# One hybrid layer: codebook mixing, sixteen-head attention and top-two expert networks

A Trainium2 kernel in raw Bass, and a series of changes to it. Each change is traced through the code, then its result is given.

The kernel keeps four batches of 1024 tokens by 128 features in `x` and works on them in eight blocks of 512 tokens. Each of the five engines runs its own program, and named semaphores order them; `Chain` also makes the vector engine wait for its own linked instructions through `dve_step`. A codebook and matrix-mixing stage is followed by an expert stage, an attention stage and a second expert stage. Attention handles four groups of four heads: `first_pass` writes scores into the two banks of `s1`, `maxima` reduces them, and the maxima are folded into `Q`. A second pass then writes scores into `big`, the scalar engine exponentiates them into `PB`, and `times_values` accumulates in `acc`, counted by `s2_done`, `exp_done` and `pv_done`.

## The inputs

The reference program's inputs, by name, type and shape:

~~~text
L0_attn_a_x: float32 [4, 1024, 128]
L0_attn_a_omega_proj_w: float32 [2016, 128]
L0_attn_a_omega_proj_b: float32 [2016]
L0_attn_a_omega_out_w: float32 [128, 64]
L0_attn_a_omega_out_b: float32 [128]
L0_attn_a_vq_proj_in_w: float32 [64, 128]
L0_attn_a_vq_proj_in_b: float32 [64]
L0_attn_a_vq_proj_out_w: float32 [128, 64]
L0_attn_a_vq_proj_out_b: float32 [128]
L0_attn_a_codebook: float32 [32, 64]
L0_attn_a_omega_mix: float32 []
L0_attn_a_vq_mix: float32 []
L0_attn_a_norm_w: float32 [128]
L0_attn_b_Wq: float32 [16, 8, 128]
L0_attn_b_bq: float32 [16, 8]
L0_attn_b_Wk: float32 [16, 8, 128]
L0_attn_b_bk: float32 [16, 8]
L0_attn_b_Wv: float32 [16, 8, 128]
L0_attn_b_bv: float32 [16, 8]
L0_attn_b_Wo: float32 [128, 128]
L0_attn_b_bo: float32 [128]
L0_ffn_router_w: float32 [8, 128]
L0_ffn_w1: float32 [8, 128, 256]
L0_ffn_w2: float32 [8, 256, 128]
~~~

## The kernel

This version passes the check below. Parts that the changes do not touch are left out, as marked.

~~~python
from contextlib import ExitStack
import concourse.bass as bass
from concourse import mybir
ALU = mybir.AluOpType
ACT = mybir.ActivationFunctionType
AX = mybir.AxisListType
F32 = mybir.dt.float32
F32R = mybir.dt.float32r
I32 = mybir.dt.int32
U32 = mybir.dt.uint32
P = 128
B, L, D = 4, 1024, 128
TPB = L // P
BLK = 512
NBLK = B * L // BLK
TPK = BLK // P
OD = 64
VD, VC = 64, 32
E, HID = 8, 256
CH = HID // P
H, DH = 16, 8
HG = 4
NG = H // HG
RB = 32
STEPS = 2 * TPB
BSTEPS = NG * STEPS
LN_EPS, RMS_EPS, NORM_EPS = 1e-5, 1e-6, 1e-12
RSQRT_MAGIC = 1597463007.0
OMEGA_HALF = OD * OD // 2
C_ID, C_NMQ, C_NMK, C_IOTA, C_ONE, C_END = 0, 128, 129, 130, 162, 163
def ds(start, n):
    return bass.ds(start, n)
class Chain:
    def __init__(self, eng, sem):
        self.eng, self.sem, self.n, self.base = eng, sem, 0, 0
    def __call__(self, ins):
        self.n += 1
        ins.then_inc(self.sem, 1)
        self.eng.wait_ge(self.sem, self.base + self.n)
    def enter(self, rounds_done, per_round):
        self.base, self.n0 = rounds_done * per_round, self.n
    def leave(self, rounds, per_round):
        assert self.n - self.n0 == per_round, (self.n - self.n0, per_round)
        self.base, self.n = 0, self.n0 + rounds * per_round
FFN_CHAIN = 23
ATT_CHAIN = 52
def hybrid_layer(nc, a, out):
    ctx = ExitStack()
    with ctx:
        def sb(name, shape, dt=F32):
            return ctx.enter_context(nc.sbuf_tensor(name, shape, dt))
        def ps(name, shape, dt=F32):
            return ctx.enter_context(nc.psum_tensor(name, shape, dt))
        def sem(name):
            return ctx.enter_context(nc.semaphore(name))
# ... lines 56 to 62 left out
        Q = sb("Q", [P, NG, L], F32R)
        PB = sb("PB", [P, 2, HG, BLK])
        SC = sb("SC", [P, 4096])
        VH = sb("VH", [P, 2048])
# ... lines 67 to 76 left out
        rwh = sb("rwh", [P, E], F32R)
        rwl = sb("rwl", [P, E], F32R)
        cst = sb("cst", [P, C_END])
        bqk = sb("bqk", [P, 2 * NG])
        nwb = sb("nwb", [P, D])
        cbb = sb("cbb", [P, D])
        small = sb("small", [P, 64])
        ones = sb("ones", [1, P])
        wexp = sb("wexp", [P, B * TPB * E])
        hb = sb("hb", [P, TPK, D])
        ident = cst[:, C_ID:C_ID + P]
        nmq, nmk = cst[:, C_NMQ:C_NMQ + 1], cst[:, C_NMK:C_NMK + 1]
        iota = cst[:, C_IOTA:C_ONE]
        one = cst[:, C_ONE:C_END].rearrange("p (a b c) -> p a b c", a=1, b=1)
        relu_b, sq_b = PB[:, 0], PB[:, 1]
        hTa = PB[:].rearrange("p a j n -> p (a j n)")
        w_om = SC[:]
        ob = SC[:, 0:1024].rearrange("p (t c) -> p t c", c=P)
        oT2 = SC[:, 1024:2048]
        MX = SC[:, 2048:2560].rearrange("p (t c) -> p t c", c=P)
        accS = SC[:, 2560:3072]
        qf = SC[:, 3072:4096].rearrange("p (u n) -> p u n", u=2)
        tA = SC[:, 0:1024].rearrange("p (u n) -> p u n", u=2)
        sqA = SC[:, 1024:1536]
        Vst = VH[:, 0:1024]
        hf = VH[:, 1024:2048].rearrange("p (u n) -> p u n", u=2)
        w1f = VH[:]
        wqf = Vg[:].rearrange("p a t j r -> p (a t j r)")[:, 0:2 * NG * P]
        st = sb("st", [P, TPK, 6])
        mv = sb("mv", [P, TPK, 2])
        ve = sb("ve", [P, TPK])
        rs = sb("rs", [P, TPK])
        nt = sb("nt", [P, TPK])
        ssq = sb("ssq", [P, NBLK * TPK])
        ve2 = sb("ve2", [P, TPK])
        rs2 = sb("rs2", [P, TPK])
# ... lines 113 to 146 left out
        vqT = sb("vqT", [VD, B])
        vnT = sb("vnT", [VD, B])
        cnT = sb("cnT", [VD, VC])
        ssn = sb("ssn", [VC, 2])
        rsn = sb("rsn", [VC, 2])
        ntn = sb("ntn", [VC, 2])
        sc4 = sb("sc4", [B, VC])
        m84 = sb("m84", [B, 8])
        ix4 = sb("ix4", [B, 8], U32)
        if4 = sb("if4", [B, 1])
        oh = sb("oh", [B, VC])
        ohT = sb("ohT", [VC, B])
        pad = sb("pad", [1, 1])
        bvc = sb("bvc", [P, 1])
        mix = small[:, 0:1]
        vqm = small[:, 1:2]
        big = ps("big", [P, 4, BLK])
        s1 = ps("s1", [P, 2, BLK])
        acc = ps("acc", [P, BLK])
        misc = ps("misc", [P, BLK])
        S = {n: sem(n) for n in (
            "x0_loaded", "x1_loaded", "x2_loaded", "x3_loaded", "cst_loaded", "w1_loaded", "w2_loaded",
            "wom_loaded", "vq_loaded", "attw_loaded", "wqk_loaded", "ub_loaded", "bu_loaded",
            "dve_step", "h_ready", "lnt_done", "ht_ready", "hlo_ready",
            "w1_split", "rw_split", "wqk_split", "km_zeroed", "pool_zeroed", "fills_done",
            "hm_ready", "vqp_done", "par_done", "par_taken", "ubt_done", "nn_ready", "om_done", "om_taken",
# ... lines 173 to 181 left out
        G_ = S.__getitem__
        x_loaded = [G_(f"x{b}_loaded") for b in range(B)]
        block = ctx.enter_context(nc.Block())
        def ln_count(kind, n):
            return NBLK * kind + n + 1
        @block.sync
        def _(sp):
            xv = a["x"].rearrange("b (p i) d -> p b (i d)", p=P)
            for b in range(B):
                sp.dma_start(x[:, b * L:(b + 1) * L], xv[:, b, :]).then_inc(x_loaded[b], 16)
                if b == 0:
                    sp.dma_start(cst[:], a["cst"]).then_inc(G_("cst_loaded"), 16)
            sp.dma_start(w1f.rearrange("p (e h) -> p e h", e=E),
                         a["w1"].rearrange("e d h -> d e h")).then_inc(G_("w1_loaded"), 16)
            sp.dma_start(w_om, a["w_om"]).then_inc(G_("wom_loaded"), 16)
            for dst, src in ((Wout, a["woutT"]), (wpi, a["wpiT"]), (wpo, a["wpoT"]), (code, a["cb"]),
                             (row[0:1, 0, :], a["bpo"]), (row[0:1, 1, :], a["bout"]), (row[0:1, 2, :], a["bo"]),
                             (bpc[:], a["bpi"].rearrange("a n -> n a")), (bpb, a["bpi"].broadcast_to([B, VD])),
                             (mix, a["mix"].broadcast_to([P, 1])), (vqm, a["vqm"].broadcast_to([P, 1])),
                             (nwb[:], a["nw"].broadcast_to([P, D])), (bvc[:], a["bv"].rearrange("a n -> n a"))):
                sp.dma_start(dst, src).then_inc(G_("vq_loaded"), 16)
            for dst, src in ((wqf[:, 0:NG * P], a["wqs"]), (wqf[:, NG * P:2 * NG * P], a["wks"]),
                             (rwf[:], a["rwT"])):
                sp.dma_start(dst, src).then_inc(G_("wqk_loaded"), 16)
            for dst, src in ((wvT[:], a["wvT"]), (woT[:], a["woT"]), (bqk[:, 0:NG], a["bqs"]),
                             (bqk[:, NG:2 * NG], a["bks"])):
                sp.dma_start(dst, src).then_inc(G_("attw_loaded"), 16)
            sp.dma_start(w2s[:], a["w2"].rearrange("e (c h) d -> h (e c) d", c=CH)).then_inc(G_("w2_loaded"), 16)
            for hv in range(2):
                if hv == 0:
                    sp.wait_ge(G_("w1_split"), 2)
                else:
                    sp.wait_ge(G_("ub_loaded"), 16 * B)
                sp.dma_start(VH[32:32 + B, :], a["b_om"][:, hv * OMEGA_HALF:(hv + 1) * OMEGA_HALF]
                             .broadcast_to([B, OMEGA_HALF])).then_inc(G_("bu_loaded"), 16)
                sp.wait_ge(G_("par_taken"), 4 * (hv + 1))
                for b in range(B):
                    sp.dma_start(Ub[hv * 32:(hv + 1) * 32, b, :],
                                 VH[b:b + 1, :].rearrange("o (i j) -> o i j", j=OD)
                                 ).then_inc(G_("ub_loaded"), 16)
            def spread_keys(done, g):
                for half in range(2):
                    sp.wait_ge(G_("qk_split"), 4 * done + 3 + half)
                    for j in range(HG):
                        sp.dma_start(Km[RB * j:RB * (j + 1), g, j, half * BLK:(half + 1) * BLK].bitcast(F32),
                                     Kst[RB * j:RB * (j + 1), :].bitcast(F32)).then_inc(G_("km_stored"), 16)
            sp.wait_ge(G_("km_zeroed"), 1)
            spread_keys(0, 0)
            spread_keys(1, 1)
            with sp.Fori(0, B - 1) as b:
                for g in range(NG):
                    spread_keys(4 * b + g + 2, (g + 2) % NG)
            spread_keys(4 * (B - 1) + 2, 2)
            spread_keys(4 * (B - 1) + 3, 3)
            ov = out.rearrange("b (p u i) d -> p b u (i d)", p=P, u=2)
            with sp.Fori(0, B) as b:
                for u in range(2):
                    sp.wait_ge(G_("comb_done"), E * (NBLK + 2 * b + u + 1))
                    sp.dma_start(ov[:, ds(b, 1), u, :], x[:, ds(b * L + u * BLK, BLK)]
                                 .rearrange("p (o n) -> p o n", o=1)).then_inc(G_("out_stored"), 16)
            sp.wait_ge(G_("out_stored"), 16 * NBLK)
        @block.gpsimd
        def _(pl):
            pl.memset(ones[0:1, :], 1.0).then_inc(G_("fills_done"), 1)
            pl.wait_ge(G_("cst_loaded"), 16)
            pl.wait_ge(G_("w1_loaded"), 16)
            pl.tensor_copy(w1h[:], w1f).then_inc(G_("w1_split"), 1)
            pl.wait_ge(G_("w1_split"), 1)
            pl.tensor_tensor(w1l[:], w1f, w1h[:].bitcast(F32), ALU.subtract).then_inc(G_("w1_split"), 1)
            pl.wait_ge(G_("wqk_loaded"), 48)
            pl.tensor_copy(rwh[:], rwf[:]).then_inc(G_("rw_split"), 1)
            pl.wait_ge(G_("rw_split"), 1)
            pl.tensor_tensor(rwl[:], rwf[:], rwh[:].bitcast(F32), ALU.subtract).then_inc(G_("rw_split"), 1)
            for g in range(NG):
                ins = pl.memset(Km[:, g].bitcast(F32), 0.0)
            ins.then_inc(G_("km_zeroed"), 1)
            def residual_add(n):
                pl.wait_ge(G_("t_ready"), n + 1)
                pl.tensor_tensor(x[:, n * BLK:(n + 1) * BLK], x[:, n * BLK:(n + 1) * BLK], tA[:, n % 2, :],
                                 ALU.add).then_inc(G_("x1_ready"), 1)
            for n in range(NBLK):
                residual_add(n)
            def low_part(kind, n):
                m = NBLK * (kind - 1) + n + 1
                pl.wait_ge(G_("ht_ready"), ln_count(kind, n))
                pl.tensor_tensor(hTl[:, ds((n % 4) * BLK, BLK)], hf_block(n), hTh[:, ds((n % 4) * BLK, BLK)]
                                 .bitcast(F32), ALU.subtract).then_inc(G_("hlo_ready"), 1)
                return m
            def hf_block(n):
                return VH[:, ds(1024 + (n % 2) * BLK, BLK)]
# ... lines 272 to 278 left out
            pl.wait_ge(G_("wqk_split"), 4)
            pl.memset(Vg[:], 0.0).then_inc(G_("pool_zeroed"), 1)
            pl.memset(MX, 0.0).then_inc(G_("mx_zeroed"), 1)
            pl.wait_ge(G_("pool_zeroed"), 1)
            pl.memset(Vg[:, :, :, :, DH:DH + 1], 1.0).then_inc(G_("pool_zeroed"), 1)
            with pl.Fori(2, NBLK) as n:
                low_part(1, n)
            def bias_block(n):
                pl.wait_ge(G_("h_ready"), ln_count(2, n))
                xb = x[:, ds(n * BLK, BLK)].rearrange("p (t c) -> p t c", c=D)
                pl.tensor_tensor(xb, xb, cbb[:].rearrange("p (o c) -> p o c", o=1).broadcast_to([P, TPK, D]),
                                 ALU.add).then_inc(G_("x_biased"), 1)
            def group_values(g):
                v = Vst.rearrange("p (t h d) -> p t h d", t=TPB, d=DH)[:, :, HG * g:HG * (g + 1), :]
                pl.tensor_tensor(Vg[:, g % 2, :, :, 0:DH], v, one.broadcast_to([P, TPB, HG, DH]), ALU.mult).then_inc(G_("vg_ready"), 1)
            low_part(2, 0)
            low_part(2, 1)
            pl.wait_ge(G_("v_stored"), 2)
            pl.wait_ge(G_("pool_zeroed"), 2)
            group_values(0)
            pl.wait_ge(G_("cbb_ready"), 1)
            bias_block(0)
            bias_block(1)
            def attention_batch(b, last):
                group_values(1)
                if not last:
                    for u in range(2):
                        low_part(2, 2 * b + 2 + u)
                        bias_block(2 * b + 2 + u)
                for g in (2, 3):
                    pl.wait_ge(G_("pv_done"), BSTEPS * b + STEPS * (g - 1))
                    group_values(g)
                if not last:
                    pl.wait_ge(G_("v_stored"), 2 * b + 4)
                    pl.wait_ge(G_("pv_done"), BSTEPS * b + STEPS * 3)
                    group_values(0)
                pl.wait_ge(G_("pv_done"), BSTEPS * b + BSTEPS)
            with pl.Fori(0, B - 1) as b:
                attention_batch(b, False)
            attention_batch(B - 1, True)
            low_part(3, 0)
            with pl.Fori(1, NBLK) as n:
                low_part(3, n)
        @block.scalar
        def _(act):
            for n in range(NBLK):
                act.wait_ge(G_("lnt_done"), ln_count(0, n))
                act.activation(hTa[:, n * BLK:(n + 1) * BLK], misc[:], ACT.Copy,
                               accum_out=hsum[:, n:n + 1]).then_inc(G_("ht_ready"), 1)
            for n in range(NBLK):
                act.wait_ge(G_("a2_done"), n + 1)
                if n:
                    act.wait_ge(G_("a2_sq"), n)
                for i in range(TPK):
                    ins = act.activation(sqA[:, i * D:(i + 1) * D], big[:, n % 4, i * P:(i + 1) * P], ACT.Square,
                                         accum_out=ssq[:, n * TPK + i:n * TPK + i + 1])
                ins.then_inc(G_("a2_sq"), 1)
            def ht_out(kind, n, guard=None):
                act.wait_ge(G_("lnt_done"), ln_count(kind, n))
                if guard is not None:
                    act.wait_ge(*guard)
                act.activation(VH[:, ds(1024 + (n % 2) * BLK, BLK)], misc[:], ACT.Copy)
                act.activation(hTh[:, ds((n % 4) * BLK, BLK)], misc[:], ACT.Copy).then_inc(G_("ht_ready"), 1)
            def lo_free(kind, n):
                return G_("hlo_ready"), NBLK * (kind - 1) + n - 1
            def experts_block(f, n, last):
                N = NBLK * f + n
# ... lines 346 to 365 left out
            def n_is(n, v):
                return isinstance(n, int) and n == v
# ... lines 368 to 380 left out
            def proj_out(count, task, g):
                u = task % 2
                act.wait_ge(G_("qkp_done"), count + task + 1)
                if not (isinstance(count, int) and count + task < 1):
                    act.wait_ge(G_("qk_split"), count + task)
                bias = bqs[:, g:g + 1] if task < 2 else bqk[:, NG + g:NG + g + 1]
                scale = DH ** -0.5 if task < 2 else 1.0
                act.activation(qf[:, u, :], misc[:], ACT.Identity, bias=bias, scale=scale)
                act.activation(tr[:], misc[:], ACT.Identity, bias=bias, scale=scale
                               ).then_inc(G_("qkp_taken"), 1)
            def v_out(count, r):
                act.wait_ge(G_("v_done"), count + r + 1)
                act.activation(Vst[:, r * BLK:(r + 1) * BLK], misc[:], ACT.Copy).then_inc(G_("v_stored"), 1)
            bqs = small[:, 8:8 + NG]
            act.wait_ge(G_("attw_loaded"), 64)
            act.activation(bqs, bqk[:, 0:NG], ACT.Copy, scale=DH ** -0.5).then_inc(G_("cb_ready"), 1)
            act.wait_ge(G_("cb_ready"), 1)
            ht_out(2, 0)
# ... lines 399 to 405 left out
            def attention_batch(b, last):
                for k in range(BSTEPS):
                    g, kk = divmod(k, STEPS)
                    for p in range(2):
                        act.wait_ge(G_("s2_done"), 2 * BSTEPS * b + 2 * k + p + 1)
                        if p == 0 and k >= 2:
                            act.wait_ge(G_("pv_done"), BSTEPS * b + k - 1)
                        act.activation(PB[:, k % 2, 2 * p:2 * p + 2, :], big[:, 2 * p:2 * p + 2, :], ACT.Exp
                                       ).then_inc(G_("exp_done"), 1)
                    if kk in (0, 8) and k > 0:
                        acc_out(b, k // 8 - 1)
                    if kk in (4, 5, 6, 7) and not (last and g >= 2):
                        proj_out(4 * (4 * b + g + 2), kk - 4, (g + 2) % NG)
                    if not last and g == 3 and kk in (9, 10):
                        if kk == 9:
                            act.wait_ge(G_("vg_ready"), 4 * b + 4)
                        v_out(2 * b + 2, kk - 9)
                    if not last and g in (0, 1) and kk == 12:
# ... lines 424 to 429 left out
            def acc_out(b, i):
                act.wait_ge(G_("pv_done"), BSTEPS * b + 8 * (i + 1))
                if i > 0:
                    act.wait_ge(G_("ot_done"), 8 * b + i)
                act.activation(accS, acc[:], ACT.Copy).then_inc(G_("acc_stored"), 1)
# ... lines 435 to 439 left out
        def _(dve):
            link = Chain(dve, G_("dve_step"))
            def rsqrt(v, y, t):
                yi = y.bitcast(I32)
                link(dve.tensor_scalar(yi, v.bitcast(I32), 1, None, ALU.arith_shift_right))
                link(dve.tensor_scalar(yi, yi, -1.0, RSQRT_MAGIC, ALU.mult, ALU.add))
                for _ in range(3):
                    link(dve.tensor_tensor(t, y, y, ALU.mult))
                    link(dve.scalar_tensor_tensor(out=t, in0=t, scalar=-0.5, in1=v, op0=ALU.mult, op1=ALU.mult))
                    link(dve.scalar_tensor_tensor(out=y, in0=t, scalar=1.5, in1=y, op0=ALU.add, op1=ALU.mult))
            def ln_stats(n):
                for i in range(TPK):
                    ins = dve.bn_stats(st[:, i, :], x[:, ds(n * BLK + i * D, D)])
                link(ins)
                dve.memset(pad[:], 0.0)
                for i in range(TPK):
                    ins = dve.bn_aggr(mv[:, i, :], st[:, i, :])
                link(ins)
                link(dve.tensor_scalar(ve[:], mv[:, :, 1], LN_EPS, None, ALU.add))
            def ln_norm(kind, n, first=False):
                if not first:
                    dve.wait_ge(G_("lnt_done"), ln_count(kind, n) - 1)
                for i in range(TPK):
                    ins = dve.tensor_scalar(hb[:, i, :], x[:, ds(n * BLK + i * D, D)], mv[:, i, 0:1],
                                            rs[:, i:i + 1], ALU.subtract, ALU.mult)
                ins.then_inc(G_("h_ready"), 1)
            def layer_norm(kind, n, first=False):
                ln_stats(n)
                rsqrt(ve[:], rs[:], nt[:])
                ln_norm(kind, n, first)
            for n in range(NBLK):
                if n % 2 == 0:
                    dve.wait_ge(x_loaded[n // 2], 16)
                layer_norm(0, n, first=(n == 0))
            dve.wait_ge(G_("ht_ready"), NBLK)
            dve.wait_ge(G_("cst_loaded"), 16)
            dve.wait_ge(G_("vq_loaded"), 13 * 16)
            hs2 = hsum[:].rearrange("p (b u) -> p b u", u=2)
            link(dve.tensor_tensor(hm[:], hs2[:, :, 0], hs2[:, :, 1], ALU.add))
            dve.tensor_scalar(hm[:], hm[:], 1.0 / L, None, ALU.mult).then_inc(G_("hm_ready"), 1)
            for c in range(8):
                if c % 4 == 0:
# ... lines 482 to 496 left out
            dve.tensor_scalar(coden, code, rsn[:, 0:1], None, ALU.mult)
            dve.tensor_scalar(v4n[:], v4[:], rsn[0:B, 1:2], None, ALU.mult).then_inc(G_("cn_ready"), 1)
            dve.wait_ge(G_("cnt_done"), 1)
            dve.tensor_copy(cnT[:], s1[0:VD, 1, 0:VC])
            dve.tensor_copy(vnT[:], s1[0:VD, 1, VC:VC + B]).then_inc(G_("cnt_taken"), 1)
            dve.wait_ge(G_("vsc_done"), 1)
            link(dve.tensor_copy(sc4[:], s1[0:B, 1, 64:64 + VC]))
            link(dve.max(m84[:], sc4[:]))
            link(dve.max_index(ix4[:], m84[:], sc4[:]))
            link(dve.tensor_copy(if4[:], ix4[:, 0:1]))
            dve.tensor_scalar(oh[:], iota[0:B, :], if4[:, 0:1], None, ALU.is_equal).then_inc(G_("oh_ready"), 1)
            dve.wait_ge(G_("oht_done"), 1)
            dve.tensor_copy(ohT[:], s1[0:VC, 1, 128:128 + B]).then_inc(G_("oht_taken"), 1)
            dve.wait_ge(G_("code_done"), 1)
            link(dve.tensor_tensor(vqT[:], s1[0:VD, 1, 160:160 + B], vT[:], ALU.subtract))
# ... lines 512 to 514 left out
            def over_b(ap):
                return ap.broadcast_to([ap.shape[0], B, D])
            link(dve.tensor_tensor(crow, s1[0:1, 0, :].rearrange("p (b d) -> p b d", b=B),
                                   over_b(row[0:1, 0:1, :]), ALU.add))
            dve.scalar_tensor_tensor(out=crow, in0=crow, scalar=vqm[0:1, :], in1=over_b(row[0:1, 3:4, :]),
                                     op0=ALU.mult, op1=ALU.add).then_inc(G_("crow_ready"), 1)
            link(dve.tensor_scalar(Wouth, Wout, 0.5, None, ALU.mult))
            dve.wait_ge(G_("ubt_done"), 1)
            dve.tensor_tensor(Nn[:], misc[0:OD, 0:B * OD].rearrange("p (b j) -> p b j", b=B), Ub,
                              ALU.subtract).then_inc(G_("nn_ready"), 1)
            for s in range(3):
# ... lines 526 to 528 left out
                if s == 0:
                    dve.scalar_tensor_tensor(out=y, in0=z, scalar=1.0 / 6.0, in1=over_b(Wouth.rearrange(
                        "p (o d) -> p o d", o=1)), op0=ALU.mult, op1=ALU.add).then_inc(G_("om_taken"), 1)
                elif s == 1:
                    dve.tensor_tensor(y, z, over_b(Wout.rearrange("p (o d) -> p o d", o=1)), ALU.add
# ... lines 534 to 538 left out
            dve.scalar_tensor_tensor(out=Mg[0:OD], in0=Mg[0:OD], scalar=mix[0:OD, :], in1=over_b(idb[0:OD]),
                                     op0=ALU.mult, op1=ALU.add).then_inc(G_("mg_ready"), 1)
            dve.wait_ge(G_("cbr_done"), 1)
            dve.tensor_tensor(cbrow, s1[0:1, 1, 256:256 + D], row[0:1, 2, :], ALU.add
# ... lines 543 to 545 left out
            for n in range(NBLK):
                dve.wait_ge(G_("a2_sq"), n + 1)
                link(dve.tensor_scalar(ve2[:], ssq[:, n * TPK:(n + 1) * TPK], 1.0 / D, RMS_EPS, ALU.mult, ALU.add))
                rsqrt(ve2[:], rs2[:], nt[:])
# ... lines 550 to 556 left out
            def n_is(n, v):
                return isinstance(n, int) and n == v
            def add_expert(f, n, e):
                N = NBLK * f + n
                dve.wait_ge(G_("y_done"), E * N + e + 1)
                if not (f == 0 and n_is(n, 0) and e == 0):
                    dve.wait_ge(G_("comb_done"), E * N + e)
                for i in range(TPK):
                    xt = x[:, ds(n * BLK + i * D, D)]
                    ins = dve.scalar_tensor_tensor(out=xt, in0=big[:, 2 + e % 2, i * D:(i + 1) * D],
                                                   scalar=wexp[:, ds((n * TPK + i) * E + e, 1)], in1=xt,
                                                   op0=ALU.mult, op1=ALU.add)
                ins.then_inc(G_("comb_done"), 1)
            def top_two(N):
                dve.wait_ge(G_("lg_done"), N + 1)
                dve.tensor_copy(lg[:], s1[:, 1, 0:TPK * E].rearrange("p (t e) -> p t e", e=E)
                                ).then_inc(G_("lg_taken"), 1)
                dve.wait_ge(G_("lg_taken"), N + 1)
                dve.memset(pad[:], 0.0)
                for i in range(TPK):
                    ins = dve.max(m8[:, i, :], lg[:, i, :])
                link(ins)
                dve.tensor_tensor(dd[:], m8[:, :, 1], m8[:, :, 0], ALU.subtract).then_inc(G_("d_ready"), 1)
                for i in range(TPK):
                    ins = dve.max_index(ix[:, i, :], m8[:, i, :], lg[:, i, :])
                link(ins)
                link(dve.tensor_copy(ixf[:], ix[:, :, 0:2]))
            def expert_weights(N, n):
                dve.wait_ge(G_("ed_ready"), N + 1)
                link(dve.tensor_scalar(eds[:], ed[:], 1.0, None, ALU.add))
                link(dve.reciprocal(pr[:, 0, :], eds[:]))
# ... lines 588 to 598 left out
            def experts_block(f, n, last):
                N = NBLK * f + n
                for e in range(E):
# ... lines 602 to 604 left out
                    rl = relu_b[:, (CH * e) % 4, :]
                    dve.tensor_tensor(sq_b[:, 2 * (e % 2), :], rl, rl, ALU.mult).then_inc(G_("sqv_done"), 1)
                    if e == 0 and not n_is(n, 0):
                        add_expert(f, n - 1, E - 1)
# ... lines 609 to 623 left out
            def experts(f):
                if f == 0:
                    dve.wait_ge(G_("x1_ready"), 1)
                layer_norm(2 * f + 1, 0)
                experts_block(f, 0, False)
                with dve.Fori(1, NBLK - 1) as n:
                    link.enter(n - 1, FFN_CHAIN)
                    experts_block(f, n, False)
                    link.leave(NBLK - 2, FFN_CHAIN)
                experts_block(f, NBLK - 1, True)
                add_expert(f, NBLK - 1, E - 1)
            experts(0)
            def split_out(count, task, g):
                dve.wait_ge(G_("qkp_taken"), count + task + 1)
                u = task % 2
                if task < 2:
                    dst, mask = Q[:, g, u * BLK:(u + 1) * BLK], nmq
                else:
                    dst, mask = Kst[:], nmk
                    if not (isinstance(count, int) and count + task == 2):
                        dve.wait_ge(G_("km_stored"), km_before(count, task))
                dve.scalar_tensor_tensor(out=dst, in0=tr[:].bitcast(F32), scalar=mask, in1=qf[:, u, :],
                                         op0=ALU.mult, op1=ALU.add).then_inc(G_("qk_split"), 1)
            def km_before(count, task):
                return count * 32 + (task - 2) * 64
            def maxima(count, kk):
                for i in range(4):
                    t, j, th = kk // 2, 2 * (kk % 2) + i // 2, i % 2
                    dve.wait_ge(G_("s1_done"), count + 4 * kk + i + 1)
                    dve.reduce_max(mxp[:, t, j, th:th + 1], s1[:, th, :], AX.X).then_inc(G_("max_done"), 1)
            def minus_max(count, half):
                dve.wait_ge(G_("max_done"), count + 32 * (half + 1))
                mh = MX.rearrange("p t (j r) -> p t j r", r=RB)
                link(dve.tensor_reduce(nm[:], mxp[:, 4 * half:4 * half + 4], AX.X, ALU.max, negate=True))
                link(dve.tensor_copy(mh[:, :, :, 24].bitcast(F32R), nm[:]))
                dve.tensor_tensor(mh[:, :, :, 25], nm[:], mh[:, :, :, 24], ALU.subtract
                                  ).then_inc(G_("mx_ready"), 1)
            def shift_queries(count, g, half):
                dve.wait_ge(G_("mxt_done"), count + half + 1)
                qh = Q[:, g, half * BLK:(half + 1) * BLK]
                dve.tensor_tensor(qh, misc[:], qh.bitcast(F32), ALU.add).then_inc(G_("q_shifted"), 1)
            def normalise(b, i):
                g, u = i // 2, i % 2
                dve.wait_ge(G_("ot_done"), 8 * b + i + 1)
                o4 = misc[:].rearrange("p (t j r) -> p t j r", t=TPK, r=RB)
                link(dve.reciprocal(rc[:], o4[:, :, :, DH]))
                dst = ob[:, TPK * u:TPK * (u + 1), HG * DH * g:HG * DH * (g + 1)]
                dve.tensor_tensor(dst.rearrange("p t (j d) -> p t j d", d=DH), o4[:, :, :, 0:DH],
                                  rc[:].rearrange("p t (j o) -> p t j o", o=1).broadcast_to([P, TPK, HG, DH]),
                                  ALU.mult).then_inc(G_("o_normed"), 1)
            layer_norm(2, 0)
            layer_norm(2, 1)
# ... lines 676 to 729 left out
        def _(pe):
            def ln_transpose(kind, n):
                pe.wait_ge(G_("h_ready"), ln_count(kind, n))
                for i in range(TPK):
                    ins = pe.transpose(misc[:, i * P:(i + 1) * P], hb[:, i, :], ident)
                ins.then_inc(G_("lnt_done"), 1)
# ... lines 736 to 755 left out
            pe.wait_ge(G_("oh_ready"), 1)
            pe.transpose(s1[0:VC, 1, 128:128 + B], oh[:], ident[0:B, 0:B]).then_inc(G_("oht_done"), 1)
            pe.wait_ge(G_("oht_taken"), 1)
            pe.matmul(s1[0:VD, 1, 160:160 + B], code, ohT[:], start=True, stop=True).then_inc(G_("code_done"), 1)
# ... lines 760 to 780 left out
            pe.wait_ge(G_("fills_done"), 1)
            pe.matmul(s1[:, 0, 0:D], ones[0:1, :], cbrow, start=True, stop=True).then_inc(G_("cbb_done"), 1)
            pe.wait_ge(G_("mg_ready"), 1)
            for n in range(NBLK):
                if n >= 4:
                    pe.wait_ge(G_("t_ready"), n - 3)
                for i in range(TPK):
                    T = n * TPK + i
# ... lines 789 to 793 left out
            def n_is(n, v):
                return isinstance(n, int) and n == v
            def three(dst, wh, wl, hoff, width=BLK):
                hh, hl = hTh[:, ds(hoff, width)], hTl[:, ds(hoff, width)]
                pe.matmul(dst, wh, hh, start=True, stop=False)
                pe.matmul(dst, wl, hh, start=False, stop=False)
                return pe.matmul(dst, wh, hl, start=False, stop=True)
            def expert_out(N, e):
                pe.wait_ge(G_("sqv_done"), E * N + e + 1)
                pe.wait_ge(G_("sqa_done"), E * N + e + 1)
                if not (n_is(N, 0) and e < 2):
                    pe.wait_ge(G_("comb_done"), E * N + e - 1)
                for i in range(TPK):
                    for c in range(CH):
                        ins = pe.matmul(big[:, 2 + e % 2, i * D:(i + 1) * D],
                                        sq_b[:, 2 * (e % 2) + c, i * P:(i + 1) * P], w2s[:, CH * e + c, :],
                                        start=(c == 0), stop=(c == CH - 1))
                ins.then_inc(G_("y_done"), 1)
            def experts_block(f, n, last):
                N = NBLK * f + n
# ... lines 814 to 816 left out
                for e in range(E):
# ... lines 818 to 821 left out
                    for c in range(CH):
# ... lines 823 to 825 left out
                        w = slice(q * P, (q + 1) * P)
                        three(big[:, q % 2, :], w1h[:, w], w1l[:, w], hoff).then_inc(G_("hid_done"), 1)
                    if e == 0 and not n_is(n, 0):
                        expert_out(N - 1, E - 1)
# ... lines 830 to 851 left out
            def project(count, task, g, b):
                wh, wl = ((wqh, wql), (wkh, wkl))[task // 2]
                three(misc[:], wh[:, g, :], wl[:, g, :], (b % 2) * 2 * BLK + (task % 2) * BLK
                      ).then_inc(G_("qkp_done"), 1)
            def values(r):
                for i in range(TPK):
                    ins = pe.matmul(misc[:, i * P:(i + 1) * P], hf[:, r, i * P:(i + 1) * P], wvT[:],
                                    start=True, stop=True)
                ins.then_inc(G_("v_done"), 1)
            def first_pass(count, g, kk, i):
                t, j, th = kk // 2, 2 * (kk % 2) + i // 2, i % 2
                if not (isinstance(count, int) and count == 0 and kk == 0 and i < 2):
                    pe.wait_ge(G_("max_done"), count + 4 * kk + i - 1)
                pe.matmul(s1[:, th, :], Q[:, g, t * P:(t + 1) * P], Km[:, g, j, th * BLK:(th + 1) * BLK],
                          start=True, stop=True).then_inc(G_("s1_done"), 1)
            def turn_maxima(count, half):
                pe.wait_ge(G_("mx_ready"), count + half + 1)
                for i in range(TPK):
                    ins = pe.transpose(misc[:, i * P:(i + 1) * P], MX[:, i, :], ident)
                ins.then_inc(G_("mxt_done"), 1)
            def turn_output(b, i):
                pe.wait_ge(G_("acc_stored"), 8 * b + i + 1)
                for t in range(TPK):
                    ins = pe.transpose(misc[:, t * P:(t + 1) * P], accS[:, t * P:(t + 1) * P], ident)
                ins.then_inc(G_("ot_done"), 1)
            def group_ready(done, g):
                pe.wait_ge(G_("qk_split"), 4 * done + 4)
                pe.wait_ge(G_("km_stored"), 128 * done + 128)
# ... lines 880 to 888 left out
                project(0, t, 0, 0)
            pe.wait_ge(G_("qkp_taken"), 4)
            values(0)
            pe.wait_ge(G_("v_stored"), 1)
            values(1)
            pe.wait_ge(G_("v_stored"), 2)
            for t in range(4):
                if t:
                    pe.wait_ge(G_("qkp_taken"), 4 + t)
                project(4, t, 1, 0)
            group_ready(0, 0)
            for kk in range(STEPS):
                for i in range(4):
                    first_pass(0, 0, kk, i)
                if kk == 9:
                    pe.wait_ge(G_("qkp_taken"), 8)
                    turn_maxima(0, 0)
            pe.wait_ge(G_("q_shifted"), 1)
            def attention_batch(b, last):
                prev = None
                for k in range(BSTEPS):
                    g, kk = divmod(k, STEPS)
                    Gn = 4 * b + g
                    more = not (last and g == 3)
                    u, t = divmod(kk, TPB)
                    def second_pass(j):
                        ins = pe.matmul(big[:, j, :], Km[:, g, j, t * P:(t + 1) * P], Q[:, g, u * BLK:(u + 1) * BLK],
                                        start=True, stop=True)
                        if j % 2:
                            ins.then_inc(G_("s2_done"), 1)
                    if kk == 0:
                        pe.wait_ge(G_("q_shifted"), 2 * Gn + 1)
                        if more:
                            group_ready(Gn + 1, (g + 1) % NG)
                    if kk == 8:
                        pe.wait_ge(G_("q_shifted"), 2 * Gn + 2)
                    for p in range(2):
                        if more:
                            first_pass(64 * (Gn + 1), (g + 1) % NG, kk, p)
                        if k > 0:
                            pe.wait_ge(G_("exp_done"), 2 * BSTEPS * b + 2 * k + p - 1)
                        second_pass(2 * p)
                        second_pass(2 * p + 1)
# ... lines 932 to 944 left out
                        task = (values, (kk - 9,), "v_stored", 2 * b + 3 + kk - 9)
                    if kk == 11 and more:
                        task = (turn_maxima, (2 * (Gn + 1), 0), "q_shifted", 2 * (Gn + 1) + 1)
                    if kk == 12 and g < 2 and not last:
                        task = (ln_transpose, (2, 2 * b + 2 + g), "ht_ready", ln_count(2, 2 * b + 2 + g))
                    if kk == 13:
                        task = (turn_output, (b, 2 * g), "o_normed", 8 * b + 2 * g + 1)
                    if task:
                        if prev is not None:
                            pe.wait_ge(*prev)
                        task[0](*task[1])
                        prev = (G_(task[2]), task[3])
                    if k > 0:
                        times_values(b, k - 1)
                times_values(b, BSTEPS - 1)
                pe.wait_ge(*prev)
                turn_output(b, 7)
                pe.wait_ge(G_("o_normed"), 8 * b + 8)
                for r in range(2):
                    if r:
                        pe.wait_ge(G_("obt_stored"), 2 * b + 1)
                    for t in range(TPK):
                        ins = pe.transpose(misc[:, t * P:(t + 1) * P], ob[:, TPK * r + t, :], ident)
                    ins.then_inc(G_("obt_done"), 1)
                pe.wait_ge(G_("obt_stored"), 2 * b + 2)
                for r in range(2):
                    if r:
                        pe.wait_ge(G_("x_added"), 2 * b + 1)
                    for t in range(TPK):
                        c = (TPK * r + t) * P
                        ins = pe.matmul(misc[:, t * P:(t + 1) * P], oT2[:, c:c + P], woT[:], start=True, stop=True)
                    ins.then_inc(G_("wo_done"), 1)
                pe.wait_ge(G_("x_added"), 2 * b + 2)
            def times_values(b, k):
                g, kk = divmod(k, STEPS)
                t = kk % TPB
                pe.wait_ge(G_("exp_done"), 2 * BSTEPS * b + 2 * k + 2)
                if kk == 0:
                    pe.wait_ge(G_("vg_ready"), 4 * b + g + 1)
                if t == 0 and k > 0:
                    pe.wait_ge(G_("acc_stored"), 8 * b + k // 8)
                for j in range(HG):
                    ins = pe.matmul(acc[RB * j:RB * (j + 1), :], Vg[:, g % 2, t, j, :], PB[:, k % 2, j, :],
                                    start=(t == 0), stop=(t == TPB - 1))
                ins.then_inc(G_("pv_done"), 1)
            with pe.Fori(0, B - 1) as b:
                attention_batch(b, False)
            attention_batch(B - 1, True)
            experts(1)
def kernel(**inputs):
# ... lines 995 to 1004 left out
    def stacked(w):
        o = np.zeros((D, NG, HG, RB), np.float32)
        t = w.reshape(NG, HG, DH, D).transpose(3, 0, 1, 2)
        for k in range(3):
            o[:, :, :, k * DH:(k + 1) * DH] = t
        return o.reshape(D, NG * P)
    def stacked_bias(v, one):
        o = np.zeros((NG, HG, RB), np.float32)
        for k in range(3):
            o[:, :, k * DH:(k + 1) * DH] = v.reshape(NG, HG, DH)
        o[:, :, 3 * DH:3 * DH + 2] = one
        return o.reshape(NG, P).T
    cst = np.zeros((P, C_END), np.float32)
    cst[:, :P] = np.eye(P)
    rows = np.arange(P) % RB
    cst[:, C_NMQ] = np.where((rows >= 2 * DH) & (rows < 3 * DH), -1.0, 0.0)
    cst[:, C_NMK] = np.where((rows >= DH) & (rows < 2 * DH), -1.0, 0.0)
    cst[:, C_IOTA:C_ONE] = np.arange(VC)
    cst[:, C_ONE] = 1.0
    arrays = {
        "x": g[pa + "x"], "cst": cst, "w_om": wom, "b_om": bom,
        "woutT": g[pa + "omega_out_w"].T, "bout": g[pa + "omega_out_b"].reshape(1, D),
        "wpiT": g[pa + "vq_proj_in_w"].T, "bpi": g[pa + "vq_proj_in_b"].reshape(1, VD),
        "wpoT": g[pa + "vq_proj_out_w"].T, "bpo": g[pa + "vq_proj_out_b"].reshape(1, D),
        "cb": g[pa + "codebook"], "mix": g[pa + "omega_mix"].reshape(1, 1),
        "vqm": g[pa + "vq_mix"].reshape(1, 1), "nw": g[pa + "norm_w"].reshape(1, D),
        "wqs": stacked(g[pb + "Wq"]), "wks": stacked(g[pb + "Wk"]),
        "bqs": stacked_bias(g[pb + "bq"], 0.0), "bks": stacked_bias(g[pb + "bk"], 1.0),
        "wvT": g[pb + "Wv"].reshape(H * DH, D).T, "bv": g[pb + "bv"].reshape(1, H * DH),
        "woT": g[pb + "Wo"].T, "bo": g[pb + "bo"].reshape(1, D),
        "rwT": g[pf + "router_w"].T, "w1": g[pf + "w1"], "w2": g[pf + "w2"],
# ... lines 1036 to 1038 left out
    for name, v in arrays.items():
        v = np.ascontiguousarray(v)
        feeds[f"in_{name}"] = v
        aps[name] = nc.dram_tensor(f"in_{name}", v.shape, mybir.dt.from_np(v.dtype), kind="ExternalInput").ap()
    res = nc.dram_tensor("out_0", (B, L, D), F32, kind="ExternalOutput").ap()
# ... lines 1044 to 1047 left out
~~~

## The check

Each version is built for the chip and then run in the instruction-level simulator with its race detector on. The run must end, and the outputs must be finite and agree with the reference within bounds. A version can fail by a data race (a PSUM bank conflict among them), a semaphore race, a deadlock, NaN or inf, wrong values, a read of memory that it has not written, or a refusal by the build. The simulator fills memory that was never written with NaN and refuses most reads of bytes that still belong to an earlier tile.

## Change 1, to the kernel above

~~~diff
--- before.py
+++ after.py
@@ -954,8 +954,9 @@
                             pe.wait_ge(*prev)
                         task[0](*task[1])
                         prev = (G_(task[2]), task[3])
-                    if k > 0:
-                        times_values(b, k - 1)
+                    if more:
+                        first_pass(2 * STEPS * (Gn + 1), (g + 1) % NG, kk, 0)
+                        first_pass(2 * STEPS * (Gn + 1), (g + 1) % NG, kk, 1)
                 times_values(b, BSTEPS - 1)
                 pe.wait_ge(*prev)
                 turn_output(b, 7)
@@ -978,7 +979,7 @@
             def times_values(b, k):
                 g, kk = divmod(k, STEPS)
                 t = kk % TPB
-                pe.wait_ge(G_("exp_done"), 2 * BSTEPS * b + 2 * k + 2)
+                pe.wait_ge(G_("exp_done"), HG * (BSTEPS * b + k + 1))
                 if kk == 0:
                     pe.wait_ge(G_("vg_ready"), 4 * b + g + 1)
                 if t == 0 and k > 0:
~~~

In `attention_batch`, the change replaces the per-step `times_values(b, k - 1)` with two further `first_pass` calls when `more` holds, and makes `times_values` wait for `HG` counts of `exp_done` per step. Two things are to be checked: whether `pv_done` and `exp_done` reach every count that is waited for, and whether the `first_pass` calls issue each `s1` product that `maxima` expects exactly once.

`times_values` raises `pv_done` once per call. After the diff it is called once per batch, by `times_values(b, BSTEPS - 1)` behind the 64 steps. The scalar engine waits at `k = 2` for `pv_done` 1, so `exp_done` stops at 4, and the tensor engine at `k = 3` waits for 5. That circle never opens, but step 0 comes before it.

In step 0 of the first batch `Gn` is 0. The loop over `p` calls `first_pass(64 * (Gn + 1), (g + 1) % NG, kk, p)` for `i` 0 and 1, and the second call waits for `max_done` 64. The added pair issues `i` 0 and 1 again with the count `2 * STEPS * (Gn + 1)`, which is 32. Its waits for 31 and 32 already hold.

The added `i = 0` matmul writes `s1[:, 0, :]`. `maxima` takes four products per step, so the left-out lines ahead of the added pair must issue `i` 2 and 3. Its `i = 2` reduction waits for `s1_done` 67, which that `i = 2` matmul brings, reads that same bank and raises `max_done` to 67. A wait for 31 says nothing about it. TensorE can write the PSUM bank while VectorE reads it, which is a data race.

Verdict: it fails with a data race.

Result: the version failed with a data race.

~~~text
PsumBankConflict: PSUM bank conflict (core 0): DVE READ(s1) and the earlier PE WRITE(s1) both use PSUM bank 4, partitions 0-31, and nothing orders them: the earlier instruction is PE instruction #1234 and engine DVE is only synchronized with PE instructions through #1232. Two engines may not access one 2048-byte PSUM bank within the same 32-partition quadrant at the same time, reads included and whether or not their bytes overlap (here partitions 0-127 on PE and 0-127 on DVE): the bank is one single-ported RAM per partition and the hardware does not arbitrate. On trn2 the NEFF runs to completion and NRT reports TRAINIUM_NC_ERROR_TYPE_PSUM_COLLISION (NRT_EXEC_COMPLETED_WITH_ERR, code 1004), a colliding read can return corrupted data and a colliding Activation or DVE write is mostly dropped; measured for every pairing of a PE write, an Activation read or write and a DVE read or write in one block, clean across quadrants and across banks. Order the two with a semaphore wait, or put them on different banks. (neuron-cc's scheduler fences such pairs, in a pass concourse does not run; Tile serializes the accesses to each PSUM bank.)
[cut]
~~~

## Change 2, to the kernel above

~~~diff
--- before.py
+++ after.py
@@ -451,7 +451,6 @@
                 for i in range(TPK):
                     ins = dve.bn_stats(st[:, i, :], x[:, ds(n * BLK + i * D, D)])
                 link(ins)
-                dve.memset(pad[:], 0.0)
                 for i in range(TPK):
                     ins = dve.bn_aggr(mv[:, i, :], st[:, i, :])
                 link(ins)
@@ -572,7 +571,6 @@
                 dve.tensor_copy(lg[:], s1[:, 1, 0:TPK * E].rearrange("p (t e) -> p t e", e=E)
                                 ).then_inc(G_("lg_taken"), 1)
                 dve.wait_ge(G_("lg_taken"), N + 1)
-                dve.memset(pad[:], 0.0)
                 for i in range(TPK):
                     ins = dve.max(m8[:, i, :], lg[:, i, :])
                 link(ins)
~~~

The change removes the `pad` memset between `bn_stats` and `bn_aggr` in `ln_stats`, and the one before `dve.max` in `top_two`. Two things are to be checked: whether the `dve_step` wait in `link` orders all four `bn_stats` writes of `st` before `bn_aggr` reads them, and whether the `lg_taken` wait orders the write of `lg` before `dve.max` reads it.

In `ln_stats` four `bn_stats` calls write `st[:, 0, :]` to `st[:, 3, :]`, and the fourth goes through `link`. `Chain.__call__` attaches `ins.then_inc(self.sem, 1)` to it and waits for that count ahead of the first `bn_aggr`. VectorE's queue is strict FIFO and an attached increment fires on completion, so the fourth call's count stands for all four writes. `ln_norm` rests on the same fact, with four writes of `hb` under one `h_ready`.

The memset of `pad` carried no increment, so the `dve_step` counts and `FFN_CHAIN` stay as they were. The Trainium skill, "VectorE: DVE Perf Modes", gives a semaphore or one intervening DVE op as each removing a stale same-engine read. The semaphore is still there.

In `top_two` one `tensor_copy` writes `lg` and raises `lg_taken` by 1, and `dve.wait_ge(G_("lg_taken"), N + 1)` stands between it and `dve.max`. Count `N + 1` needs the copy of block `N`, so all four `dve.max` calls read finished values.

Verdict: it passes the check.

Result: the version passed the check.

## Change 3, to the kernel above

~~~diff
--- before.py
+++ after.py
@@ -243,7 +243,6 @@
         @block.gpsimd
         def _(pl):
             pl.memset(ones[0:1, :], 1.0).then_inc(G_("fills_done"), 1)
-            pl.wait_ge(G_("cst_loaded"), 16)
             pl.wait_ge(G_("w1_loaded"), 16)
             pl.tensor_copy(w1h[:], w1f).then_inc(G_("w1_split"), 1)
             pl.wait_ge(G_("w1_split"), 1)
~~~

The change removes the GpSimd engine's wait on `cst_loaded` at the start of its program. Two things are to be checked: whether the waits that remain order the load of `cst` before `group_values` reads `one`, and whether every GpSimd instruction ahead of `group_values` is independent of `cst`.

`group_values(0)` is the first call that reads `one`, which is column 162 of `cst`. Ahead of it `low_part(2, 0)` waits for `ht_ready` at `ln_count(2, 0)`, which is 17. The scalar engine raises that count in `ht_out(2, 0)` after `lnt_done` 17, the tensor engine raises `lnt_done` in `ln_transpose` after `h_ready` 17, and the vector engine raises `h_ready` in `layer_norm(2, 0)`.

The vector engine's program has `dve.wait_ge(G_("cst_loaded"), 16)` behind its first eight layer norms and ahead of the rest. Its 17th `h_ready` therefore follows the full 16 of the load. Through these four engines the load is ordered before `group_values` reads `one`.

The instructions that follow the removed line use `w1f`, `w1h`, `w1l`, `rwf`, `rwh`, `rwl` and `Km`. The reads of loaded data keep `pl.wait_ge(G_("w1_loaded"), 16)` and `pl.wait_ge(G_("wqk_loaded"), 48)`. `residual_add` uses `x` and `tA`, `low_part` uses `VH`, `hTh` and `hTl`, and the later memsets fill `Vg` and `MX`. Each of these operands lies outside `cst`, so starting them earlier needs nothing from that load.

Verdict: it passes the check.

Result: the version passed the check.

## Change 4, on top of change 2

~~~diff
--- before.py
+++ after.py
@@ -27,7 +27,7 @@
 LN_EPS, RMS_EPS, NORM_EPS = 1e-5, 1e-6, 1e-12
 RSQRT_MAGIC = 1597463007.0
 OMEGA_HALF = OD * OD // 2
-C_ID, C_NMQ, C_NMK, C_IOTA, C_ONE, C_END = 0, 128, 129, 130, 162, 163
+C_ID, C_NMQ, C_NMK, C_IOTA, C_END = 0, 128, 129, 130, 162
 def ds(start, n):
     return bass.ds(start, n)
 class Chain:
@@ -86,8 +86,7 @@
         hb = sb("hb", [P, TPK, D])
         ident = cst[:, C_ID:C_ID + P]
         nmq, nmk = cst[:, C_NMQ:C_NMQ + 1], cst[:, C_NMK:C_NMK + 1]
-        iota = cst[:, C_IOTA:C_ONE]
-        one = cst[:, C_ONE:C_END].rearrange("p (a b c) -> p a b c", a=1, b=1)
+        iota = cst[:, C_IOTA:C_END]
         relu_b, sq_b = PB[:, 0], PB[:, 1]
         hTa = PB[:].rearrange("p a j n -> p (a j n)")
         w_om = SC[:]
@@ -97,7 +96,7 @@
         accS = SC[:, 2560:3072]
         qf = SC[:, 3072:4096].rearrange("p (u n) -> p u n", u=2)
         tA = SC[:, 0:1024].rearrange("p (u n) -> p u n", u=2)
-        sqA = SC[:, 1024:1536]
+        sqA = SC[:, 1024:1152]
         Vst = VH[:, 0:1024]
         hf = VH[:, 1024:2048].rearrange("p (u n) -> p u n", u=2)
         w1f = VH[:]
@@ -252,9 +251,6 @@
             pl.tensor_copy(rwh[:], rwf[:]).then_inc(G_("rw_split"), 1)
             pl.wait_ge(G_("rw_split"), 1)
             pl.tensor_tensor(rwl[:], rwf[:], rwh[:].bitcast(F32), ALU.subtract).then_inc(G_("rw_split"), 1)
-            for g in range(NG):
-                ins = pl.memset(Km[:, g].bitcast(F32), 0.0)
-            ins.then_inc(G_("km_zeroed"), 1)
             def residual_add(n):
                 pl.wait_ge(G_("t_ready"), n + 1)
                 pl.tensor_tensor(x[:, n * BLK:(n + 1) * BLK], x[:, n * BLK:(n + 1) * BLK], tA[:, n % 2, :],
@@ -289,8 +285,10 @@
                 pl.tensor_tensor(xb, xb, cbb[:].rearrange("p (o c) -> p o c", o=1).broadcast_to([P, TPK, D]),
                                  ALU.add).then_inc(G_("x_biased"), 1)
             def group_values(g):
-                v = Vst.rearrange("p (t h d) -> p t h d", t=TPB, d=DH)[:, :, HG * g:HG * (g + 1), :]
-                pl.tensor_tensor(Vg[:, g % 2, :, :, 0:DH], v, one.broadcast_to([P, TPB, HG, DH]), ALU.mult).then_inc(G_("vg_ready"), 1)
+                pl.wait_ge(G_("w1_loaded"), 16)
+                pl.tensor_copy(Vg[:, g % 2, :, :, 0:DH],
+                               Vst.rearrange("p (t h d) -> p t h d", t=TPB, d=DH)[:, :, HG * g:HG * (g + 1), :]
+                               ).then_inc(G_("vg_ready"), 1)
             low_part(2, 0)
             low_part(2, 1)
             pl.wait_ge(G_("v_stored"), 2)
@@ -327,10 +325,8 @@
                                accum_out=hsum[:, n:n + 1]).then_inc(G_("ht_ready"), 1)
             for n in range(NBLK):
                 act.wait_ge(G_("a2_done"), n + 1)
-                if n:
-                    act.wait_ge(G_("a2_sq"), n)
-                for i in range(TPK):
-                    ins = act.activation(sqA[:, i * D:(i + 1) * D], big[:, n % 4, i * P:(i + 1) * P], ACT.Square,
+                for i in range(TPK):
+                    ins = act.activation(sqA, big[:, n % 4, i * P:(i + 1) * P], ACT.Square,
                                          accum_out=ssq[:, n * TPK + i:n * TPK + i + 1])
                 ins.then_inc(G_("a2_sq"), 1)
             def ht_out(kind, n, guard=None):
@@ -451,6 +447,7 @@
                 for i in range(TPK):
                     ins = dve.bn_stats(st[:, i, :], x[:, ds(n * BLK + i * D, D)])
                 link(ins)
+                dve.wait_ge(x_loaded[0], 16)
                 for i in range(TPK):
                     ins = dve.bn_aggr(mv[:, i, :], st[:, i, :])
                 link(ins)
@@ -571,6 +568,7 @@
                 dve.tensor_copy(lg[:], s1[:, 1, 0:TPK * E].rearrange("p (t e) -> p t e", e=E)
                                 ).then_inc(G_("lg_taken"), 1)
                 dve.wait_ge(G_("lg_taken"), N + 1)
+                dve.wait_ge(x_loaded[0], 16)
                 for i in range(TPK):
                     ins = dve.max(m8[:, i, :], lg[:, i, :])
                 link(ins)
@@ -1017,8 +1015,7 @@
     rows = np.arange(P) % RB
     cst[:, C_NMQ] = np.where((rows >= 2 * DH) & (rows < 3 * DH), -1.0, 0.0)
     cst[:, C_NMK] = np.where((rows >= DH) & (rows < 2 * DH), -1.0, 0.0)
-    cst[:, C_IOTA:C_ONE] = np.arange(VC)
-    cst[:, C_ONE] = 1.0
+    cst[:, C_IOTA:] = np.arange(VC)
     arrays = {
         "x": g[pa + "x"], "cst": cst, "w_om": wom, "b_om": bom,
         "woutT": g[pa + "omega_out_w"].T, "bout": g[pa + "omega_out_b"].reshape(1, D),
~~~

The change drops `one` and the `Km` memsets, makes `group_values` a copy, gives the `Square` activations of the `a2_done` loop one 128-column `sqA` without the `a2_sq` wait, and adds waits on loaded semaphores. Two things are to be checked: whether successive writes of `sqA` are ordered, and whether `km_zeroed` reaches 1 with `Km` zero wherever `spread_keys` does not write.

`TPK` is 4, so each block issues four `Square` activations, and all four now write `SC[:, 1024:1152]`. In the version it starts from, `sqA[:, i * D:(i + 1) * D]` gave each its own 128 of 512 columns, and `act.wait_ge(G_("a2_sq"), n)` separated the blocks. Now `act.wait_ge(G_("a2_done"), n + 1)` stands ahead of the first activation, and the `a2_sq` increment hangs on the fourth. Between `i = 0` and `i = 1` of block 0 nothing is raised or awaited.

The Trainium skill, "ScalarE: Activation LUTs", states that back-to-back ACTIVATEs overlap, so the two writes of `sqA` are unordered: a data race. The sums have a column of `ssq` each, so a chip would lose only scratch values; it is the check's ordering rule that breaks.

The diff also removes `ins.then_inc(G_("km_zeroed"), 1)`, while `sp.wait_ge(G_("km_zeroed"), 1)` stays. The sync engine would park ahead of `spread_keys`. Attention needs those keys only after the `Square` loop, so the race is met first.

Verdict: it fails with a data race.

Result: the version failed with a data race.

~~~text
RaceCondition: Single-core race (core 0)
WRITE(SC) without proper synchronization with prior op WRITE(SC) which is Activation instruction #9, but this WRITE is only synchronized with Activation instructions through #8.
Prior Instruction I-488 : ACT Activation wait:S[a2_done]>=1 out=[dt.float32@SC_set+1024:[[4096, 128], [1, 128]], dt.float32@ssq_set:[[32, 128], [1, 1]]] in=[dt.float32@big_set:[[2048, 128], [1, 128]], 0, 1, 0] func=ActivationFunctionType.Square 
Current Instruction I-489 : ACT Activation out=[dt.float32@SC_set+1024:[[4096, 128], [1, 128]], dt.float32@ssq_set+1:[[32, 128], [1, 1]]] in=[dt.float32@big_set+128:[[2048, 128], [1, 128]], 0, 1, 0] func=ActivationFunctionType.Square 
~~~

## Change 5, on top of change 2

~~~diff
--- before.py
+++ after.py
@@ -27,7 +27,7 @@
 LN_EPS, RMS_EPS, NORM_EPS = 1e-5, 1e-6, 1e-12
 RSQRT_MAGIC = 1597463007.0
 OMEGA_HALF = OD * OD // 2
-C_ID, C_NMQ, C_NMK, C_IOTA, C_ONE, C_END = 0, 128, 129, 130, 162, 163
+C_ID, C_NMQ, C_NMK, C_IOTA, C_END = 0, 128, 129, 130, 162
 def ds(start, n):
     return bass.ds(start, n)
 class Chain:
@@ -86,8 +86,7 @@
         hb = sb("hb", [P, TPK, D])
         ident = cst[:, C_ID:C_ID + P]
         nmq, nmk = cst[:, C_NMQ:C_NMQ + 1], cst[:, C_NMK:C_NMK + 1]
-        iota = cst[:, C_IOTA:C_ONE]
-        one = cst[:, C_ONE:C_END].rearrange("p (a b c) -> p a b c", a=1, b=1)
+        iota = cst[:, C_IOTA:C_END]
         relu_b, sq_b = PB[:, 0], PB[:, 1]
         hTa = PB[:].rearrange("p a j n -> p (a j n)")
         w_om = SC[:]
@@ -97,7 +96,7 @@
         accS = SC[:, 2560:3072]
         qf = SC[:, 3072:4096].rearrange("p (u n) -> p u n", u=2)
         tA = SC[:, 0:1024].rearrange("p (u n) -> p u n", u=2)
-        sqA = SC[:, 1024:1536]
+        sqA = SC[:, 1024:1152]
         Vst = VH[:, 0:1024]
         hf = VH[:, 1024:2048].rearrange("p (u n) -> p u n", u=2)
         w1f = VH[:]
@@ -156,7 +155,6 @@
         if4 = sb("if4", [B, 1])
         oh = sb("oh", [B, VC])
         ohT = sb("ohT", [VC, B])
-        pad = sb("pad", [1, 1])
         bvc = sb("bvc", [P, 1])
         mix = small[:, 0:1]
         vqm = small[:, 1:2]
@@ -243,7 +241,6 @@
         @block.gpsimd
         def _(pl):
             pl.memset(ones[0:1, :], 1.0).then_inc(G_("fills_done"), 1)
-            pl.wait_ge(G_("cst_loaded"), 16)
             pl.wait_ge(G_("w1_loaded"), 16)
             pl.tensor_copy(w1h[:], w1f).then_inc(G_("w1_split"), 1)
             pl.wait_ge(G_("w1_split"), 1)
@@ -252,9 +249,6 @@
             pl.tensor_copy(rwh[:], rwf[:]).then_inc(G_("rw_split"), 1)
             pl.wait_ge(G_("rw_split"), 1)
             pl.tensor_tensor(rwl[:], rwf[:], rwh[:].bitcast(F32), ALU.subtract).then_inc(G_("rw_split"), 1)
-            for g in range(NG):
-                ins = pl.memset(Km[:, g].bitcast(F32), 0.0)
-            ins.then_inc(G_("km_zeroed"), 1)
             def residual_add(n):
                 pl.wait_ge(G_("t_ready"), n + 1)
                 pl.tensor_tensor(x[:, n * BLK:(n + 1) * BLK], x[:, n * BLK:(n + 1) * BLK], tA[:, n % 2, :],
@@ -289,8 +283,10 @@
                 pl.tensor_tensor(xb, xb, cbb[:].rearrange("p (o c) -> p o c", o=1).broadcast_to([P, TPK, D]),
                                  ALU.add).then_inc(G_("x_biased"), 1)
             def group_values(g):
-                v = Vst.rearrange("p (t h d) -> p t h d", t=TPB, d=DH)[:, :, HG * g:HG * (g + 1), :]
-                pl.tensor_tensor(Vg[:, g % 2, :, :, 0:DH], v, one.broadcast_to([P, TPB, HG, DH]), ALU.mult).then_inc(G_("vg_ready"), 1)
+                pl.wait_ge(G_("w1_loaded"), 16)
+                pl.tensor_copy(Vg[:, g % 2, :, :, 0:DH],
+                               Vst.rearrange("p (t h d) -> p t h d", t=TPB, d=DH)[:, :, HG * g:HG * (g + 1), :]
+                               ).then_inc(G_("vg_ready"), 1)
             low_part(2, 0)
             low_part(2, 1)
             pl.wait_ge(G_("v_stored"), 2)
@@ -327,10 +323,8 @@
                                accum_out=hsum[:, n:n + 1]).then_inc(G_("ht_ready"), 1)
             for n in range(NBLK):
                 act.wait_ge(G_("a2_done"), n + 1)
-                if n:
-                    act.wait_ge(G_("a2_sq"), n)
-                for i in range(TPK):
-                    ins = act.activation(sqA[:, i * D:(i + 1) * D], big[:, n % 4, i * P:(i + 1) * P], ACT.Square,
+                for i in range(TPK):
+                    ins = act.activation(sqA, big[:, n % 4, i * P:(i + 1) * P], ACT.Square,
                                          accum_out=ssq[:, n * TPK + i:n * TPK + i + 1])
                 ins.then_inc(G_("a2_sq"), 1)
             def ht_out(kind, n, guard=None):
@@ -451,6 +445,7 @@
                 for i in range(TPK):
                     ins = dve.bn_stats(st[:, i, :], x[:, ds(n * BLK + i * D, D)])
                 link(ins)
+                dve.wait_ge(x_loaded[0], 16)
                 for i in range(TPK):
                     ins = dve.bn_aggr(mv[:, i, :], st[:, i, :])
                 link(ins)
@@ -571,6 +566,7 @@
                 dve.tensor_copy(lg[:], s1[:, 1, 0:TPK * E].rearrange("p (t e) -> p t e", e=E)
                                 ).then_inc(G_("lg_taken"), 1)
                 dve.wait_ge(G_("lg_taken"), N + 1)
+                dve.wait_ge(x_loaded[0], 16)
                 for i in range(TPK):
                     ins = dve.max(m8[:, i, :], lg[:, i, :])
                 link(ins)
@@ -1017,8 +1013,7 @@
     rows = np.arange(P) % RB
     cst[:, C_NMQ] = np.where((rows >= 2 * DH) & (rows < 3 * DH), -1.0, 0.0)
     cst[:, C_NMK] = np.where((rows >= DH) & (rows < 2 * DH), -1.0, 0.0)
-    cst[:, C_IOTA:C_ONE] = np.arange(VC)
-    cst[:, C_ONE] = 1.0
+    cst[:, C_IOTA:] = np.arange(VC)
     arrays = {
         "x": g[pa + "x"], "cst": cst, "w_om": wom, "b_om": bom,
         "woutT": g[pa + "omega_out_w"].T, "bout": g[pa + "omega_out_b"].reshape(1, D),
~~~

The change drops `one`, `pad`, the `cst_loaded` wait and the `Km` memsets on GpSimd, makes `group_values` a copy, and shares one 128-column `sqA` among the `Square` activations without the `a2_sq` wait. Two things are to be checked: whether the sync engine's wait on `km_zeroed` is met with `Km` initialised, and whether successive writes of `sqA` are ordered.

`sp.wait_ge(G_("km_zeroed"), 1)` stands ahead of the first `spread_keys`, and the diff removes the increment it counts together with the memsets. `spread_keys` writes 32 partitions, `RB * j` onward, of each `Km[:, g, j]`, while `first_pass` reads all 128, so the other 96 also lose their zeros. The sync engine would park at that wait. Its input loads and the `Ub` stores precede the wait, and `km_stored` is first awaited in the attention stage, by `split_out`, so the codebook stage still runs.

In that stage the scalar engine issues `TPK` = 4 `Square` activations per block. All four now name `sqA`, the 128 columns `SC[:, 1024:1152]`, where the version it starts from gave each its own 128 of 512. The `a2_done` wait precedes `i = 0`, and `ins.then_inc(G_("a2_sq"), 1)` belongs to `i = 3`.

From `i = 0` to `i = 1` of block 0 no semaphore passes, and consecutive ACTIVATEs overlap on ScalarE. Two writes of the same bytes are unordered, a data race. The sums in `ssq` have separate columns, so a chip would lose only scratch; the check's rule is what breaks.

Verdict: it fails with a data race.

Result: the version failed with a data race.

~~~text
RaceCondition: Single-core race (core 0)
WRITE(SC) without proper synchronization with prior op WRITE(SC) which is Activation instruction #9, but this WRITE is only synchronized with Activation instructions through #8.
Prior Instruction I-487 : ACT Activation wait:S[a2_done]>=1 out=[dt.float32@SC_set+1024:[[4096, 128], [1, 128]], dt.float32@ssq_set:[[32, 128], [1, 1]]] in=[dt.float32@big_set:[[2048, 128], [1, 128]], 0, 1, 0] func=ActivationFunctionType.Square 
Current Instruction I-488 : ACT Activation out=[dt.float32@SC_set+1024:[[4096, 128], [1, 128]], dt.float32@ssq_set+1:[[32, 128], [1, 1]]] in=[dt.float32@big_set+128:[[2048, 128], [1, 128]], 0, 1, 0] func=ActivationFunctionType.Square 
~~~

## Change 6, to the kernel above

~~~diff
--- before.py
+++ after.py
@@ -898,7 +898,7 @@
                 project(4, t, 1, 0)
             group_ready(0, 0)
             for kk in range(STEPS):
-                for i in range(4):
+                for i in range(2):
                     first_pass(0, 0, kk, i)
                 if kk == 9:
                     pe.wait_ge(G_("qkp_taken"), 8)
~~~

The change makes the tensor engine's loop before the first `attention_batch` issue two `first_pass` calls per `kk` instead of four. Two things are to be checked: whether `s1_done` and `max_done` reach the counts that `maxima` and `first_pass` wait for, and whether every column of `mxp` that `minus_max` reduces for the first group is written.

For `kk = 0` the loop now calls `first_pass(0, 0, 0, 0)` and `first_pass(0, 0, 0, 1)`. Both are exempt from the `max_done` wait, and they bring `s1_done` to 2. The next call is `kk = 1`, `i = 0`, whose wait `count + 4 * kk + i - 1` is for `max_done` 3.

On the vector engine `maxima` still runs `for i in range(4)`. For `kk = 0` it waits for `s1_done` 1, 2, 3 and 4. The first two are met, and their reductions bring `max_done` to 2. At `i = 2` it waits for `s1_done` 3. That count needs the tensor engine's next matmul, which waits for `max_done` 3, and that count needs this very reduction. Both counts stay at 2, and the circle is closed.

`i` 2 and 3 select `j` 1 or 3, so the loop holds no product for the odd heads. When the engines stop, `mxp[:, 0, 0, 0:1]` and `mxp[:, 0, 0, 1:2]` are written. `minus_max` waits for `max_done` 32, so the unwritten columns are never reduced; the program deadlocks before that.

Verdict: it deadlocks.

Result: the version deadlocked.

~~~text
DeadlockException: Deadlock detected!
simulate(): machine quiescent with 53 timeline(s) still parked — deadlock:
  core 0 I-12216: parked on SemWait { wait: SyncWait { sync_type: semaphore, id: 116, ant_name: Some("ht_ready"), wait_mode: sem_ge_reg, wait_value: None, wait_reg: Some("Pool_tmp_356") }, receive_overhead_ns: 8 }
  core 0 I-129: parked on SemWait { wait: SyncWait { sync_type: semaphore, id: 173, ant_name: Some("qk_split"), wait_mode: sem_ge_reg, wait_value: None, wait_reg: Some("SP_tmp_126") }, receive_overhead_ns: 0 }
  core 0 I-4057: parked on SemWait { wait: SyncWait { sync_type: semaphore, id: 166, ant_name: Some("s1_done"), wait_mode: sem_ge_imm, wait_value: Some(3), wait_reg: None }, receive_overhead_ns: 7 }
[cut]
~~~
